# A change to a kernel

A Trainium2 kernel in Tile for eight cores. Each change is traced through the code before it is run; then its result is given, and at the end why.

## The inputs

From the reference program:

~~~python
kernel_name = 'mk_sandwich_d1_jaxref_r8_7156fe'
_drawn_inputs = setup_float32
def setup_float32(seed: int=0):
    np.random.seed(seed)
    _w = jnp.asarray
    def _L0_attn_setup():
        import jax, jax.numpy as jnp
        import numpy as np
        N_EMBD = 128
        N_HEAD = 16
        HEAD_SIZE = 64
        LN_EPS = 0.001
        key = jax.random.key(0)
        ks = jax.random.split(key, 7)
        B, S, D, H, E = (4, 256, N_EMBD, N_HEAD, HEAD_SIZE)
        x = jax.random.normal(ks[0], (B, S, D), dtype=jnp.float32)
        scale = 1.0 / np.sqrt(D)
        Wq = jax.random.normal(ks[1], (H, D, E), dtype=jnp.float32) * scale
        Wk = jax.random.normal(ks[2], (H, D, E), dtype=jnp.float32) * scale
        Wv = jax.random.normal(ks[3], (H, D, E), dtype=jnp.float32) * scale
        Wo = jax.random.normal(ks[4], (H * E, D), dtype=jnp.float32) * scale
        gamma = jnp.ones((D,), dtype=jnp.float32)
        beta = jnp.zeros((D,), dtype=jnp.float32)
        return {'x': x, 'Wq': Wq, 'Wk': Wk, 'Wv': Wv, 'Wo': Wo, 'gamma': gamma, 'beta': beta}
    _L0_attn_in = _L0_attn_setup()
    def _L0_ffn_setup():
        import jax, jax.numpy as jnp
        import numpy as np
        S, B, H, F, E, K = (256, 4, 128, 512, 8, 2)
        key = jax.random.key(0)
        k1, k2, k3, k4 = jax.random.split(key, 4)
        scale_h = 1.0 / np.sqrt(H)
        scale_f = 1.0 / np.sqrt(F)
        return {'x': jax.random.normal(k1, (S, B, H), dtype=jnp.float32), 'router_w': jax.random.normal(k2, (H, E), dtype=jnp.float32) * scale_h, 'w1': jax.random.normal(k3, (E, H, F), dtype=jnp.float32) * scale_h, 'w2': jax.random.normal(k4, (E, F, H), dtype=jnp.float32) * scale_f}
    _L0_ffn_in = _L0_ffn_setup()
    _d = {'L0_attn_x': _L0_attn_in['x'], 'L0_attn_Wq': _L0_attn_in['Wq'], 'L0_attn_Wk': _L0_attn_in['Wk'], 'L0_attn_Wv': _L0_attn_in['Wv'], 'L0_attn_Wo': _L0_attn_in['Wo'], 'L0_attn_gamma': _L0_attn_in['gamma'], 'L0_attn_beta': _L0_attn_in['beta'], 'L0_ffn_router_w': _L0_ffn_in['router_w'], 'L0_ffn_w1': _L0_ffn_in['w1'], 'L0_ffn_w2': _L0_ffn_in['w2']}
    _x0 = _d['L0_attn_x']
    _d['L0_attn_x'] = jax.random.normal(jax.random.fold_in(jax.random.key(0), 1), (16, 256, 128), dtype=_x0.dtype)
    del _x0
    return _d
def setup_float32(seed=0):
    import zlib
    import numpy as np
    out = dict(_drawn_inputs(seed))
    spreads = {'L0_attn_gamma': (1.0, 0.2), 'L0_attn_beta': (0.0, 0.1)}
    factors = {}
    for name, (base, spread) in spreads.items():
        noise = np.random.default_rng([zlib.crc32(name.encode()), seed]).standard_normal(out[name].shape)
        drawn = base * np.exp(spread * noise) if base else spread * noise
        out[name] = jnp.asarray(drawn.astype(out[name].dtype))
    for name, factor in factors.items():
        out[name] = (out[name] * factor).astype(out[name].dtype)
    return out
def setup_inputs():
    return {k: jnp.asarray(v).astype(jnp.bfloat16) for k, v in setup_float32(0).items()}
~~~

## The kernel

This version passes the check below. Parts that the changes do not touch are left out, as marked.

~~~python
from contextlib import ExitStack
import concourse.bass as bass
from concourse import mybir
from concourse.libnrt import get_dma_mask_from_physical, logical_to_physical_core_id, PhysicalAddress
from concourse.masks import make_identity
F32 = mybir.dt.float32
# ... lines 7 to 13 stand in the diff
    def __init__(self, name, engs, emit, deps, alloc, frees, ready, after, row):
        self.name, self.engs, self.emit, self.deps = name, engs, emit, deps
        self.alloc, self.frees, self.ready, self.after, self.row = alloc, frees, ready, after, row
class Graph:
    def __init__(self):
        self.nodes, self.by = [], {}
    def add(self, name, engs, emit, deps=(), alloc=(), frees=(), ready=0.0, after=(), row=False):
        node = Node(name, engs, emit, list(deps), list(alloc), list(frees), ready, list(after), row)
        self.nodes.append(node)
        self.by[name] = node
    def priorities(self):
        succ = {n.name: [] for n in self.nodes}
        for n in self.nodes:
            for d in n.deps:
                succ[d].append((n.name, CROSS))
            for d in n.after:
                succ[d].append((n.name, 0.0))
        prio = {}
        def path(name):
            stack = [name]
            while stack:
                top = stack[-1]
                todo = [x for x, _ in succ[top] if x not in prio]
# ... lines 37 to 40 left out
                dur = min(self.by[top].engs.values())
# ... lines 42 to 46 left out
    def order(self):
        prio = self.priorities()
        free_at = dict.fromkeys("PAVGS", 0.0)
        done, where, out = {}, {}, []
        slots = {tag: [0.0] * n for tag, n in NBUF.items()}
        held, left = {}, {}
        for n in self.nodes:
            for key in n.frees:
                left[key] = left.get(key, 0) + 1
        row_mode = False
        todo = list(self.nodes)
        while todo:
            options = {}
            for n in todo:
                if any(d not in done for d in n.deps):
                    continue
                start_buf = 0.0
                for tag, k in n.alloc:
# ... lines 65 to 67 left out
                for eng, dur in n.engs.items():
                    t = max(free_at[eng], n.ready, start_buf + (CROSS if start_buf else 0.0))
                    for d in n.deps:
                        t = max(t, done[d] + (SAME[eng] if where[d] == eng else CROSS))
                    if eng == "P" and n.row != row_mode:
                        dur = dur + 0.1
                    options.setdefault(eng, []).append((t, -prio[n.name], dur, n))
            best = None
            for eng, cands in options.items():
                first = min(c[0] for c in cands)
                cand = min((c for c in cands if c[0] <= first + 0.15), key=lambda c: (c[1], c[0]))
                others = [o for e2, cs in options.items() if e2 != eng for o in cs if o[3] is cand[3]]
                if any(o[0] + o[2] < cand[0] + cand[2] - 1e-9 for o in others):
# ... lines 81 to 93 left out
                    cand = min((c for c in rest if c[0] <= first + 0.15), key=lambda c: (c[1], c[0]))
# ... lines 95 to 100 left out
            if eng == "P":
                row_mode = n.row
            for tag, k in n.alloc:
                for _ in range(k):
                    i = slots[tag].index(min(slots[tag]))
                    slots[tag][i] = float("inf")
                    held.setdefault((tag, n.name), []).append(i)
            for tag, owner in n.frees:
# ... lines 109 to 111 left out
            out.append((t, len(out), eng, n))
        out.sort(key=lambda o: (o[0], o[1]))
# ... lines 114 to 116 left out
def kernel(tc, ins, outs):
    nc = tc.nc
    out = outs[0]
    x = ins["L0_attn_x"]
    with ExitStack() as es:
# ... lines 122 to 130 stand in the diff
        wv = const.tile([128, 16, 64], BF, name="wv")
        wo = const.tile([128, 8, 128], BF, name="wo")
        gam = const.tile([128, 128], BF, name="gam")
        bet = const.tile([128, 128], BF, name="bet")
        rwb = const.tile([128, 8], BF, name="rwb")
        rw = const.tile([128, 8], F32, name="rw")
        w1 = const.tile([128, 8, 512], BF, name="w1")
        w2 = const.tile([128, 8, 4, 128], BF, name="w2")
        ident = const.tile([128, 128], BF, name="ident")
# ... lines 140 to 158 left out
                out=w2[:, e : e + 4, :, :],
                in_=ins["L0_ffn_w2"][e : e + 4, :, :].rearrange("e (p c) d -> p e c d", p=128),
            )
        nc.scalar.preload_act_table(ACTF.Exp)
# ... lines 163 to 169 stand in the diff
        make_identity(nc, ident[:])
        v65 = const.tile([128, 4, 16, 65], BF, name="v65")
        nc.gpsimd.memset(v65[:, :, :, 64:65], 1.0)
        xnb = const.tile([128, 4, 128], BF, name="xnb")
        xn = const.tile([128, 4, 128], F32, name="xn")
        xT = const.tile([128, 4, 128], BF, name="xT")
        rall = const.tile([128, 16, 4], F32, name="rall")
        heads = [const.tile([128, 8, 2, 128], BF, name=f"heads{b}") for b in range(2)]
# ... lines 178 to 185 stand in the diff
        xtTs = [const.tile([128, 2, 128], BF, name=f"xtT_{b}") for b in range(2)]
        T = {}
        def evac(eng, dst, src):
            if eng == "A":
                nc.scalar.copy(dst, src)
            else:
                nc.vector.tensor_copy(dst, src)
        def ln_nodes(g, key, src, eps, deps, ready=(0.0, 0.0), split=False):
            mv = const.tile([128, 2, 2], F32, name=f"mv_{key}")
            rs = const.tile([128, 2], F32, name=f"rs_{key}")
            st = const.tile([128, 2, 6], F32, name=f"st_{key}")
            T[key + "mv"], T[key + "rs"] = mv, rs
            def bn(i):
                return lambda e: nc.vector.bn_stats(out=st[:, i, :], in_=src()[:, i, :])
            def ag(i):
                return lambda e: nc.vector.bn_aggr(out=mv[:, i, :], in_=st[:, i, :])
            for i in range(2):
                g.add(f"{key}BN{i}", {"V": 0.202}, bn(i), [deps[i]] if deps else [], ready=ready[i])
            for i in range(2):
                g.add(f"{key}AG{i}", {"V": 0.075}, ag(i), [f"{key}BN{i}"])
            for i, part in enumerate((slice(0, 1), slice(1, 2)) if split else (slice(0, 2),)):
                n = part.stop - part.start
                def ep(e, part=part):
                    eng = nc.vector if e == "V" else nc.gpsimd
                    eng.tensor_scalar(out=rs[:, part], in0=mv[:, part, 1], scalar1=eps, scalar2=None, op0=ALU.add)
                def pw(e, part=part, n=n):
                    nc.gpsimd.tensor_tensor(out=rs[:, part], in0=rs[:, part], in1=mhalf[:, 0:n], op=ALU.pow)
                g.add(f"{key}EP{i}", {"G": 0.08}, ep, [f"{key}AG{i}"] if split else [f"{key}AG0", f"{key}AG1"])
                g.add(f"{key}PW{i}", {"G": 0.505 if split else 0.664}, pw, [f"{key}EP{i}"])
            T[key + "PW"] = [f"{key}PW0", f"{key}PW{int(split)}"]
        def x_nodes(g, b):
            key = f"x{b}"
            ln_nodes(g, key, lambda: x_sb[:, 2 * b : 2 * b + 2, :], 1e-5, None, ready=((11.1, 11.1), (11.6, 11.6))[b])
            mv, rs = T[key + "mv"], T[key + "rs"]
            def nb(i):
                n = 2 * b + i
                return lambda e: nc.vector.tensor_scalar(
                    out=xnb[:, n, :], in0=x_sb[:, n, :], scalar1=mv[:, i, 0:1], scalar2=rs[:, i : i + 1], op0=ALU.subtract, op1=ALU.mult
                )
            def nf(i):
                n = 2 * b + i
                return lambda e: nc.gpsimd.tensor_scalar(
                    out=xn[:, n, :], in0=x_sb[:, n, :], scalar1=mv[:, i, 0:1], scalar2=rs[:, i : i + 1], op0=ALU.subtract, op1=ALU.mult
                )
            for i in range(2):
# ... lines 231 to 263 stand in the diff
        def qk_evac(u, e):
            qk = T[f"qk{u}"] = work.tile([128, 2, 256], BF, name="qk", bufs=NBUF["qk"])
            evac(e, qk[:], T.pop(f"pq{u}")[:])
        def normalise(u, e):
            b, p = divmod(u, 8)
            if e == "A":
                for st in range(2):
                    for j in range(2):
                        nc.scalar.activation(
                            heads[b][:, p, st, 64 * j : 64 * j + 64],
                            T[f"a{u}"][:, st, j, 0:64],
                            ACTF.Copy,
                            scale=rall[:, u, 2 * st + j : 2 * st + j + 1],
                        )
                return
            nc.vector.tensor_tensor(
                out=heads[b][:, p, :, :].rearrange("p a (j e) -> p (a j) e", e=64),
                in0=T[f"a{u}"][:, :, :, 0:64].rearrange("p a j e -> p (a j) e"),
                in1=rall[:, u, :].unsqueeze(2).to_broadcast([128, 4, 64]),
                op=ALU.mult,
            )
        def reciprocal(u):
# ... lines 286 to 303 stand in the diff
                        r = slice(64 * j, 64 * j + 64)
                        nc.tensor.matmul(
                            ss[j][:, lo:hi], lhsT=qk[r, 1, 128 * c : 128 * c + 128], rhs=qk[r, 0, 128 * c : 256], start=True, stop=True
                        )
            def ex(j):
                def emit(e):
                    if j == 0:
                        T[f"pe{u}"] = work.tile([128, 2, 3, 128], BF, name="pe", bufs=NBUF["pe"])
                    nc.scalar.activation(
                        T[f"pe{u}"][:, j, :, :].rearrange("p c s -> p (c s)"), T[f"s{u}"][j][:], ACTF.Exp, scale=0.125
                    )
                return emit
            def causal(e):
# ... lines 317 to 322 left out
                    fill=0.0,
                    base=0,
                    channel_multiplier=-1,
# ... lines 326 to 340 stand in the diff
                f"AV{u}",
# ... lines 342 to 366 stand in the diff
            z = const.tile([128, 2, 128], F32, name=f"z_{b}")
            x1 = const.tile([128, 2, 128], F32, name=f"x1_{b}")
            xt = const.tile([128, 2, 128], F32, name=f"xt_{b}")
            xtTf = const.tile([128, 2, 128], F32, name=f"xtTf_{b}")
            small8 = {n: const.tile([128, 2, 8], F32, name=f"{n}_{b}") for n in ("m8", "d", "sel", "t", "u", "e")}
            m8, d, sel, t, u, ee = (small8[n] for n in ("m8", "d", "sel", "t", "u", "e"))
            sm = const.tile([128, 2], F32, name=f"sm_{b}")
            gt = gates[b]
# ... lines 375 to 388 stand in the diff
                def zg(e, i=i):
# ... lines 390 to 396 stand in the diff
                        out=z[:, i, :], in0=z[:, i, :], scalar=T[k + "yrs"][:, i : i + 1], in1=bet[:], op0=ALU.mult, op1=ALU.add
                    )
                g.add(f"{k}ZB{i}", {"V": 0.263}, zb, [f"{k}ZG{i}", T[k + "yPW"][i]])
            ln_nodes(g, k + "z", lambda: z, 1e-5, [k + "ZB0", k + "ZB1"], split=b == 1)
            for i in range(2):
                def zc(e, i=i):
                    (nc.vector if e == "V" else nc.gpsimd).tensor_scalar(out=z[:, i, :], in0=z[:, i, :], scalar1=T[k + "zmv"][:, i, 0:1], scalar2=None, op0=ALU.subtract)
                g.add(f"{k}ZC{i}", {"V": 0.196, "G": 0.763}, zc, [f"{k}zAG{i}"])
            for i in range(2):
                def x1_(e, i=i):
                    nc.vector.scalar_tensor_tensor(
                        out=x1[:, i, :], in0=z[:, i, :], scalar=T[k + "zrs"][:, i : i + 1], in1=x_sb[:, 2 * b + i, :], op0=ALU.mult, op1=ALU.add
                    )
                def perm(e, i=i):
                    for j in range(2):
                        nc.sync.dma_start(out=x1ps[b][64 * i : 64 * i + 64, j, :], in_=x1[j::2, i, :])
                g.add(f"{k}X1{i}", {"V": 0.263}, x1_, [f"{k}ZC{i}", T[k + "zPW"][i]])
                g.add(f"{k}PM{i}", {"S": 1.2}, perm, [f"{k}X1{i}"])
            ln_nodes(g, k + "w", lambda: x1, 1e-5, [k + "X10", k + "X11"], split=b == 1)
            for i in range(2):
                def xt_(e, i=i):
                    (nc.vector if e == "V" else nc.gpsimd).tensor_scalar(
# ... lines 419 to 421 left out
                        scalar2=T[k + "wrs"][:, i : i + 1],
                        op0=ALU.subtract,
                        op1=ALU.mult,
# ... lines 425 to 445 stand in the diff
                for i in range(2):
                    nc.vector.max(out=m8[:, i, :], in_=T[k + "lg"][:, i, :])
            def diff(e):
# ... lines 449 to 458 stand in the diff
                (0.169, lambda e: nc.vector.reciprocal(u[:], u[:])),
                (0.085, lambda e: nc.vector.scalar_tensor_tensor(out=ee[:], in0=t[:], scalar=1.0, in1=u[:], op0=ALU.add, op1=ALU.mult)),
                (0.085, lambda e: nc.vector.reduce_sum(sm[:], ee[:], axis=mybir.AxisListType.X)),
                (0.081, lambda e: nc.vector.reciprocal(sm[:], sm[:])),
                (0.085, lambda e: nc.vector.tensor_tensor(out=ee[:], in0=ee[:], in1=sel[:], op=ALU.mult)),
                (0.085, lambda e: nc.vector.tensor_tensor(out=gt[:], in0=ee[:], in1=sm[:].unsqueeze(2).to_broadcast([128, 2, 8]), op=ALU.mult)),
            ]
            last = k + "TH"
            for n, (dur, emit) in enumerate(steps):
                g.add(f"{k}G{n}", {"V": dur}, emit, [last] + ([k + "SEL"] if n == 5 else []))
                last = f"{k}G{n}"
        def ffn_nodes(g, b, table):
            acc = accs[b]
            for e_ in range(8):
                k = 8 * b + e_
# ... lines 474 to 480 stand in the diff
                def act(h, k=k):
                    def emit(e):
                        if h == 0:
                            T[f"hid{k}"] = work.tile([128, 4, 256], BF, name="hid", bufs=NBUF["hid"])
                        nc.scalar.activation(T[f"hid{k}"][:, 2 * h : 2 * h + 2, :], T.pop(f"hp{k}{h}")[:], ACTF.Gelu_apprx_tanh)
                    return emit
                def down(i, k=k, ex=e_):
# ... lines 488 to 494 stand in the diff
                    return emit
                def comb(i, k=k, ex=e_):
                    def emit(e):
                        gs = gates[b][:, i, ex : ex + 1]
                        o = T[f"o{k}"]
                        if ex == 0:
                            nc.vector.tensor_scalar(out=acc[:, i, :], in0=o[:, i, :], scalar1=gs, scalar2=None, op0=ALU.mult)
                        else:
                            nc.vector.scalar_tensor_tensor(
                                out=acc[:, i, :], in0=o[:, i, :], scalar=gs, in1=acc[:, i, :], op0=ALU.mult, op1=ALU.add
# ... lines 505 to 518 stand in the diff
                        f"DN{k}{i}",
# ... lines 520 to 526 stand in the diff
                for i in range(2):
                    g.add(
                        f"CB{k}{i}",
# ... lines 530 to 536 stand in the diff
            ln_nodes(g, k, lambda: acc, 1e-5, [f"CB{8 * b + 7}0", f"CB{8 * b + 7}1"], split=b == 1)
            for i in range(2):
                def fc(e, i=i):
                    nc.vector.tensor_scalar(out=f[:, i, :], in0=acc[:, i, :], scalar1=T[k + "mv"][:, i, 0:1], scalar2=None, op0=ALU.subtract)
                g.add(f"{k}FC{i}", {"V": 0.196}, fc, [f"{k}AG{i}"])
# ... lines 542 to 548 stand in the diff
            c = const.tile([128, 64], F32, name="c_ok")
# ... lines 550 to 556 stand in the diff
                {"V": 0.1},
                lambda e: nc.vector.tensor_scalar(out=c[:], in0=r, scalar1=1e-25, scalar2=None, op0=ALU.is_ge),
                [f"R{u}" for u in range(16)],
            )
            g.add(
                "FB",
                {"V": 0.135},
                lambda e: nc.vector.scalar_tensor_tensor(out=c[:], in0=r, scalar=1e25, in1=c[:], op0=ALU.is_le, op1=ALU.mult),
# ... lines 565 to 577 stand in the diff
        x_nodes(g, 1)
        for b in range(2):
            for half in range(2):
                for n in range(2):
                    v_nodes(g, 2 * b + n, half)
            for p in range(8):
                unit_nodes(g, 8 * b + p)
        GROUPS = ([(0, 4), (4, 2), (6, 2)], [(8, 4), (12, 2), (14, 2)])
# ... lines 586 to 593 stand in the diff
            lambda e: nc.scalar.preload_act_table(ACTF.Gelu_apprx_tanh),
            [f"E{u}{j}" for u in range(16) for j in range(2)],
        )
        for b in range(2):
            for u0, n in GROUPS[b]:
                head_nodes(g, u0, n)
            chain_nodes(g, b, [u0 for u0, n in GROUPS[b]])
# ... lines 601 to 606 stand in the diff
                print("ND %.2f %s %s" % (t_, eng, node.name))
                node.emit(eng)
                if node.name == "DN151":
                    bad = nc.values_load(flag[0:1, 0:1], min_val=0, max_val=1)
        def safe_attention():
            for b in range(2):
                for p in range(8):
                    un = 8 * b + p
# ... lines 615 to 626 stand in the diff
                            nc.gpsimd.affine_select(
                                out=ss[:, 0:w],
                                in_=ss[:, 0:w],
                                pattern=[[-1, w]],
# ... lines 631 to 633 left out
                                channel_multiplier=1,
                            )
                            nm = small.tile([128, 1], F32, name="nm")
                            nc.vector.reduce_max(nm[:], ss[:, 0:w], axis=mybir.AxisListType.X)
# ... lines 638 to 644 stand in the diff
                            nc.vector.tensor_copy(pT[:, 0 : i + 1, :], pt[:, 0 : i + 1, :])
                            for c in range(i + 1):
                                nc.tensor.matmul(
                                    a[:, i, j, :], lhsT=pT[:, c, :], rhs=v65[:, 2 * b + c, 2 * p + j, :], start=(c == 0), stop=(c == i)
                                )
                    reciprocal(un)
                    normalise(un, "V")
        with tc.If(bad > 0, preferred_fallthrough_block=False):
            safe_attention()
            redo = Graph()
            for name in ("ID", "x0NF0", "x0NF1", "x1NF0", "x1NF1"):
                redo.by[name] = g.by[name]
            for b in range(2):
                for u0, n in GROUPS[b]:
                    head_nodes(redo, u0, n)
                chain_nodes(redo, b, [u0 for u0, n in GROUPS[b]])
# ... lines 661 to 688 stand in the diff
~~~

## The check

Each version is built for the chip and then run in the instruction-level simulator with its race detector on. The run must end, and the outputs must be finite and agree with the reference within bounds. A version can fail by a data race, a semaphore race, a deadlock, NaN or inf, wrong values, a read of memory that it has not written, or a refusal by the build. The simulator fills memory that was never written with NaN and refuses most reads of bytes that still belong to an earlier tile. Tile gives a tile its slot at its first write; tiles of one tag take their slots in the order in which the code first writes them, while other ready work may be reordered; a deadlock over slots is found when the kernel is built.

## Change 1, to the kernel above

~~~diff
--- before.py
+++ after.py
@@ -7,7 +7,7 @@
 BF = mybir.dt.bfloat16
 ALU = mybir.AluOpType
 ACTF = mybir.ActivationFunctionType
-NBUF = {"s": 3, "a": 2, "q": 3, "pe": 8, "qk": 10, "hid": 4}
+NBUF = {"p": 8, "pe": 8, "qk": 10, "hid": 4}
 CROSS = 0.19
 SAME = {"P": 0.0, "A": 0.1, "V": 0.13, "G": 0.1, "S": 0.0}
 class Node:
@@ -122,9 +122,7 @@
         const = es.enter_context(tc.tile_pool(name="const", bufs=1))
         work = es.enter_context(tc.tile_pool(name="work", bufs=2))
         small = es.enter_context(tc.tile_pool(name="small", bufs=4))
-        ps_s = es.enter_context(tc.tile_pool(name="ps_s", bufs=NBUF["s"], space=bass.MemoryType.PSUM))
-        ps_a = es.enter_context(tc.tile_pool(name="ps_a", bufs=NBUF["a"], space=bass.MemoryType.PSUM))
-        ps_q = es.enter_context(tc.tile_pool(name="ps_q", bufs=NBUF["q"], space=bass.MemoryType.PSUM))
+        psum = es.enter_context(tc.tile_pool(name="psum", bufs=NBUF["p"], space=bass.MemoryType.PSUM))
         x_sb = const.tile([128, 4, 128], BF, name="x_sb")
         wq = const.tile([128, 16, 64], BF, name="wq")
         wk = const.tile([128, 16, 64], BF, name="wk")
@@ -163,7 +161,7 @@
         warm = const.tile([128, 512], BF, name="warm")
         nc.vector.memset(warm[:], 0.0)
         for _ in range(10):
-            pw = ps_q.tile([128, 512], F32, name="pw", tag="q")
+            pw = psum.tile([128, 512], F32, name="pw", tag="p")
             nc.tensor.matmul(pw[:], lhsT=warm[:, 0:128], rhs=warm[:], start=True, stop=True)
         mhalf = const.tile([128, 4], F32, name="mhalf")
         nc.gpsimd.memset(mhalf[:], -0.5)
@@ -178,8 +176,12 @@
         hTs = [const.tile([128, 8, 2, 128], BF, name=f"hT{b}") for b in range(2)]
         ones = const.tile([128, 1], F32, name="ones")
         flag = const.tile([1, 1], mybir.dt.int32, name="flag")
-        every = const.tile([128, 8, 512], BF, name="every")
-        x2 = const.tile([128, 2, 2, 128], BF, name="x2")
+        x2s = [const.tile([128, 258 - 2 * b], BF, name=f"x2_{b}") for b in range(2)]
+        ev0 = const.tile([128, 8, 258], BF, name="ev0")
+        ev1 = const.tile([128, 8, 256], BF, name="ev1")
+        redone = const.tile([128, 8, 256], BF, name="redone")
+        anybad = const.tile([1, 1], F32, name="anybad")
+        anybad_i = const.tile([1, 1], mybir.dt.int32, name="anybad_i")
         accs = [const.tile([128, 2, 128], F32, name=f"acc_{b}") for b in range(2)]
         gates = [const.tile([128, 2, 8], F32, name=f"g_{b}") for b in range(2)]
         x1ps = [const.tile([128, 2, 128], F32, name=f"x1p_{b}") for b in range(2)]
@@ -231,33 +233,33 @@
                 g.add(f"{key}NB{i}", {"V": 0.223}, nb(i), [T[key + "PW"][i]])
                 g.add(f"{key}NF{i}", {"G": 0.763}, nf(i), [T[key + "PW"][i]])
             def tr(e):
-                pt = T["pt"] = ps_q.tile([128, 2, 128], BF, name="pt", tag="q")
+                pt = T["pt"] = psum.tile([128, 2, 128], BF, name="pt", tag="p")
                 for i in range(2):
                     nc.tensor.transpose(pt[:, i, :], xnb[:, 2 * b + i, :], ident[:])
-            g.add(f"{key}TR", {"P": 0.14}, tr, [f"{key}NB0", f"{key}NB1"], alloc=[("q", 1)])
+            g.add(f"{key}TR", {"P": 0.14}, tr, [f"{key}NB0", f"{key}NB1"], alloc=[("p", 1)])
             g.add(
                 f"{key}XT",
                 {"V": 0.198, "A": 0.28},
                 lambda e: evac(e, xT[:, 2 * b : 2 * b + 2, :], T.pop("pt")[:]),
                 [f"{key}TR"],
-                frees=[("q", f"{key}TR")],
+                frees=[("p", f"{key}TR")],
             )
         def v_nodes(g, n, half):
             key = f"v{n}{half}"
             def mm(e):
-                pv = T[key] = ps_q.tile([128, 8, 64], F32, name="pv", tag="q")
+                pv = T[key] = psum.tile([128, 8, 64], F32, name="pv", tag="p")
                 nc.tensor.matmul(pv[:], lhsT=xT[:, n, :], rhs=wv[:, half * 8 : half * 8 + 8, :], start=True, stop=True)
-            g.add(key, {"P": 0.263}, mm, [f"x{n // 2}XT"], alloc=[("q", 1)], ready=(14.0, 16.1)[half])
+            g.add(key, {"P": 0.263}, mm, [f"x{n // 2}XT"], alloc=[("p", 1)], ready=(14.0, 16.1)[half])
             g.add(
                 key + "E",
                 {"A": 0.478, "V": 0.598},
                 lambda e: evac(e, v65[:, n, half * 8 : half * 8 + 8, 0:64], T.pop(key)[:]),
                 [key],
-                frees=[("q", key)],
+                frees=[("p", key)],
             )
         def qk_mm(u):
             b, p = divmod(u, 8)
-            pq = T[f"pq{u}"] = ps_q.tile([128, 2, 256], F32, name="pq", tag="q")
+            pq = T[f"pq{u}"] = psum.tile([128, 2, 256], F32, name="pq", tag="p")
             rhs = xT[:, 2 * b : 2 * b + 2, :]
             nc.tensor.matmul(pq[:, 0, :], lhsT=wq[:, 2 * p : 2 * p + 2, :], rhs=rhs, start=True, stop=True)
             nc.tensor.matmul(pq[:, 1, :], lhsT=wk[:, 2 * p : 2 * p + 2, :], rhs=rhs, start=True, stop=True)
@@ -286,18 +288,18 @@
             nc.vector.reciprocal(rall[:, u, :], T[f"a{u}"][:, :, :, 64].rearrange("p a j -> p (a j)"))
         def unit_nodes(g, u):
             b, p = divmod(u, 8)
-            g.add(f"QK{u}", {"P": 0.263}, lambda e: qk_mm(u), [f"x{b}XT"], alloc=[("q", 1)], ready=14.0 if p < 4 else 15.5)
+            g.add(f"QK{u}", {"P": 0.263}, lambda e: qk_mm(u), [f"x{b}XT"], alloc=[("p", 1)], ready=14.0 if p < 4 else 15.5)
             g.add(
                 f"QKE{u}",
                 {"A": 0.478, "V": 0.598},
                 lambda e: qk_evac(u, e),
                 [f"QK{u}"],
                 alloc=[("qk", 1)],
-                frees=[("q", f"QK{u}")],
+                frees=[("p", f"QK{u}")],
             )
             def sc(e):
                 qk = T[f"qk{u}"]
-                ss = T[f"s{u}"] = [ps_s.tile([128, 384], F32, name="s", tag="s") for _ in range(2)]
+                ss = T[f"s{u}"] = [psum.tile([128, 384], F32, name="s", tag="p") for _ in range(2)]
                 for c in range(2):
                     lo, hi = (0, 256) if c == 0 else (256, 384)
                     for j in range(2):
@@ -326,15 +328,15 @@
                 )
             def av(e):
                 pe = T[f"pe{u}"]
-                a = T[f"a{u}"] = ps_a.tile([128, 2, 2, 65], F32, name="a", tag="a")
+                a = T[f"a{u}"] = psum.tile([128, 2, 2, 65], F32, name="a", tag="p")
                 for j in range(2):
                     h = 2 * p + j
                     nc.tensor.matmul(a[:, 0, j, :], lhsT=pe[:, j, 0, :], rhs=v65[:, 2 * b, h, :], start=True, stop=True)
                     nc.tensor.matmul(a[:, 1, j, :], lhsT=pe[:, j, 1, :], rhs=v65[:, 2 * b, h, :], start=True, stop=False)
                     nc.tensor.matmul(a[:, 1, j, :], lhsT=pe[:, j, 2, :], rhs=v65[:, 2 * b + 1, h, :], start=False, stop=True)
-            g.add(f"S{u}", {"P": 0.2}, sc, [f"QKE{u}"], alloc=[("s", 2)], frees=[("qk", f"QKE{u}")], row=True)
-            g.add(f"E{u}0", {"A": 0.371}, ex(0), [f"S{u}"], alloc=[("pe", 1)], frees=[("s", f"S{u}")])
-            g.add(f"E{u}1", {"A": 0.371}, ex(1), [f"S{u}", f"E{u}0"], frees=[("s", f"S{u}")])
+            g.add(f"S{u}", {"P": 0.2}, sc, [f"QKE{u}"], alloc=[("p", 2)], frees=[("qk", f"QKE{u}")], row=True)
+            g.add(f"E{u}0", {"A": 0.371}, ex(0), [f"S{u}"], alloc=[("pe", 1)], frees=[("p", f"S{u}")])
+            g.add(f"E{u}1", {"A": 0.371}, ex(1), [f"S{u}", f"E{u}0"], frees=[("p", f"S{u}")])
             g.add(f"C{u}", {"G": 0.579}, causal, [f"E{u}0", f"E{u}1"])
             h = p // 4
             g.add(
@@ -342,25 +344,25 @@
                 {"P": 0.21},
                 av,
                 [f"C{u}", f"v{2 * b}{h}E", f"v{2 * b + 1}{h}E"],
-                alloc=[("a", 1)],
+                alloc=[("p", 1)],
                 frees=[("pe", f"E{u}0")],
             )
             g.add(f"R{u}", {"V": 0.09}, lambda e: reciprocal(u), [f"AV{u}"])
-            g.add(f"N{u}", {"V": 0.335, "A": 0.46}, lambda e: normalise(u, e), [f"R{u}"], frees=[("a", f"AV{u}")])
+            g.add(f"N{u}", {"V": 0.335, "A": 0.46}, lambda e: normalise(u, e), [f"R{u}"], frees=[("p", f"AV{u}")])
         def head_nodes(g, u, n):
             b, c = divmod(u, 8)
             def tr(e):
-                ph = T[f"ph{u}"] = ps_q.tile([128, n, 2, 128], BF, name="ph", tag="q")
+                ph = T[f"ph{u}"] = psum.tile([128, n, 2, 128], BF, name="ph", tag="p")
                 for p in range(n):
                     for st in range(2):
                         nc.tensor.transpose(ph[:, p, st, :], heads[b][:, c + p, st, :], ident[:])
-            g.add(f"HT{u}", {"P": 0.132 * n}, tr, [f"N{u + k}" for k in range(n)], alloc=[("q", 1)])
+            g.add(f"HT{u}", {"P": 0.132 * n}, tr, [f"N{u + k}" for k in range(n)], alloc=[("p", 1)])
             g.add(
                 f"HTE{u}",
                 {"V": 0.065 + 0.133 * n, "A": 0.05 + 0.214 * n},
                 lambda e: evac(e, hTs[b][:, c : c + n, :, :], T.pop(f"ph{u}")[:]),
                 [f"HT{u}"],
-                frees=[("q", f"HT{u}")],
+                frees=[("p", f"HT{u}")],
             )
         def chain_nodes(g, b, groups):
             k = f"c{b}"
@@ -375,14 +377,14 @@
             def wo_mm(i):
                 def emit(e):
                     if i == 0:
-                        T[k + "y"] = ps_q.tile([128, 2, 128], F32, name="y", tag="q")
+                        T[k + "y"] = psum.tile([128, 2, 128], F32, name="y", tag="p")
                     y = T[k + "y"][:, i, :]
                     nc.tensor.matmul(y, lhsT=identf[:], rhs=xn[:, 2 * b + i, :], start=True, stop=False)
                     for p in range(8):
                         nc.tensor.matmul(y, lhsT=hTs[b][:, p, i, :], rhs=wo[:, p, :], start=False, stop=(p == 7))
                 return emit
             evs = [f"HTE{u0}" for u0 in groups]
-            g.add(k + "WO0", {"P": 0.75}, wo_mm(0), evs + [f"x{b}NF0", "ID"], alloc=[("q", 1)])
+            g.add(k + "WO0", {"P": 0.75}, wo_mm(0), evs + [f"x{b}NF0", "ID"], alloc=[("p", 1)])
             g.add(k + "WO1", {"P": 0.75}, wo_mm(1), evs + [f"x{b}NF1", k + "WO0"])
             ln_nodes(g, k + "y", lambda: T[k + "y"], 1e-3, [k + "WO0", k + "WO1"], split=b == 1)
             for i in range(2):
@@ -390,7 +392,7 @@
                     nc.vector.scalar_tensor_tensor(
                         out=z[:, i, :], in0=T[k + "y"][:, i, :], scalar=T[k + "ymv"][:, i, 0:1], in1=gam[:], op0=ALU.subtract, op1=ALU.mult
                     )
-                g.add(f"{k}ZG{i}", {"V": 0.263}, zg, [f"{k}yAG{i}"], frees=[("q", k + "WO0")])
+                g.add(f"{k}ZG{i}", {"V": 0.263}, zg, [f"{k}yAG{i}"], frees=[("p", k + "WO0")])
             for i in range(2):
                 def zb(e, i=i):
                     nc.vector.scalar_tensor_tensor(
@@ -425,21 +427,21 @@
                     )
                 def tr(e, i=i):
                     if i == 0:
-                        T[k + "ptx"] = ps_q.tile([128, 2, 128], F32, name="ptx", tag="q")
+                        T[k + "ptx"] = psum.tile([128, 2, 128], F32, name="ptx", tag="p")
                     nc.tensor.transpose(T[k + "ptx"][:, i, :], xt[:, i, :], identf[:])
                 g.add(f"{k}XT{i}", {"V": 0.256, "G": 0.763}, xt_, [T[k + "wPW"][i]])
-                g.add(f"{k}TR{i}", {"P": 0.213}, tr, [f"{k}XT{i}"] + ([k + "TR0"] if i else []), alloc=[] if i else [("q", 1)])
+                g.add(f"{k}TR{i}", {"P": 0.213}, tr, [f"{k}XT{i}"] + ([k + "TR0"] if i else []), alloc=[] if i else [("p", 1)])
             g.add(k + "XB", {"V": 0.331, "A": 0.264}, lambda e: evac(e, xtTs[b][:], T[k + "ptx"][:]), [k + "TR0", k + "TR1"])
             g.add(
                 k + "XF",
                 {"A": 0.264, "V": 0.331},
                 lambda e: evac(e, xtTf[:], T[k + "ptx"][:]),
                 [k + "XB"],
-                frees=[("q", k + "TR0")],
+                frees=[("p", k + "TR0")],
             )
             xtTi = xtTf[:].rearrange("p n s -> p (n s)").rearrange("p (s i) -> p s i", i=2)
             def lg_mm(e):
-                lg = T[k + "lg"] = ps_q.tile([128, 2, 8], F32, name="lg", tag="q")
+                lg = T[k + "lg"] = psum.tile([128, 2, 8], F32, name="lg", tag="p")
                 for i in range(2):
                     nc.tensor.matmul(lg[:, i, :], lhsT=xtTi[:, :, i], rhs=rw[:], start=True, stop=True)
             def top8(e):
@@ -449,10 +451,10 @@
                 nc.vector.tensor_tensor(out=d[:], in0=T[k + "lg"][:], in1=m8[:, :, 0:1].to_broadcast([128, 2, 8]), op=ALU.subtract)
             def pick(e):
                 nc.vector.tensor_tensor(out=sel[:], in0=T[k + "lg"][:], in1=m8[:, :, 1:2].to_broadcast([128, 2, 8]), op=ALU.is_ge)
-            g.add(k + "LG", {"P": 0.45}, lg_mm, [k + "XF"], alloc=[("q", 1)])
+            g.add(k + "LG", {"P": 0.45}, lg_mm, [k + "XF"], alloc=[("p", 1)])
             g.add(k + "M8", {"V": 0.15}, top8, [k + "LG"])
-            g.add(k + "D", {"V": 0.085}, diff, [k + "M8"], frees=[("q", k + "LG")])
-            g.add(k + "SEL", {"V": 0.085}, pick, [k + "M8"], frees=[("q", k + "LG")])
+            g.add(k + "D", {"V": 0.085}, diff, [k + "M8"], frees=[("p", k + "LG")])
+            g.add(k + "SEL", {"V": 0.085}, pick, [k + "M8"], frees=[("p", k + "LG")])
             g.add(k + "TH", {"A": 0.107}, lambda e: nc.scalar.activation(t[:], d[:], ACTF.Tanh, scale=0.5), [k + "D"])
             steps = [
                 (0.077, lambda e: nc.vector.tensor_scalar(out=u[:], in0=t[:], scalar1=-1.0, scalar2=1.0, op0=ALU.mult, op1=ALU.add)),
@@ -474,7 +476,7 @@
                 def up(h, k=k, ex=e_):
                     def emit(e):
                         w1e = w1[:, ex, :].rearrange("p (f c) -> p f c", c=4)
-                        hp = T[f"hp{k}{h}"] = ps_s.tile([128, 2, 256], F32, name="hp", tag="s")
+                        hp = T[f"hp{k}{h}"] = psum.tile([128, 2, 256], F32, name="hp", tag="p")
                         for c in range(2):
                             nc.tensor.matmul(hp[:, c, :], lhsT=w1e[:, :, 2 * h + c], rhs=xtTs[b][:], start=True, stop=True)
                     return emit
@@ -488,7 +490,7 @@
                     def emit(e):
                         hid = T[f"hid{k}"][:].rearrange("p c (s i) -> p c s i", i=2)
                         if i == 0:
-                            T[f"o{k}"] = ps_a.tile([128, 2, 128], F32, name="o", tag="a")
+                            T[f"o{k}"] = psum.tile([128, 2, 128], F32, name="o", tag="p")
                         o = T[f"o{k}"]
                         for c in range(4):
                             nc.tensor.matmul(o[:, i, :], lhsT=hid[:, c, :, i], rhs=w2[:, ex, c, :], start=(c == 0), stop=(c == 3))
@@ -505,14 +507,14 @@
                             )
                     return emit
                 for h in range(2):
-                    g.add(f"UP{k}{h}", {"P": 0.263}, up(h), [f"c{b}XB"], alloc=[("s", 1)], after=[f"UP{k}0"] if h else [f"DN{k - 2}1"] if k > 1 else [])
+                    g.add(f"UP{k}{h}", {"P": 0.263}, up(h), [f"c{b}XB"], alloc=[("p", 1)], after=[f"UP{k}0"] if h else [f"DN{k - 2}1"] if k > 1 else [])
                     g.add(
                         f"GE{k}{h}",
                         {"A": 0.478},
                         act(h),
                         [f"UP{k}{h}"] + table + ([f"GE{k}0"] if h else []),
                         alloc=[] if h else [("hid", 1)],
-                        frees=[("s", f"UP{k}{h}")],
+                        frees=[("p", f"UP{k}{h}")],
                     )
                 for i in range(2):
                     g.add(
@@ -520,7 +522,7 @@
                         {"P": 0.27},
                         down(i),
                         [f"GE{k}0", f"GE{k}1"] + ([f"DN{k}0"] if i else []),
-                        alloc=[] if i else [("a", 1)],
+                        alloc=[] if i else [("p", 1)],
                         frees=[("hid", f"GE{k}0")],
                         after=[] if i else ([f"UP{k + 1}1"] if k < 15 else []) + ([f"CB{k - 2}1"] if k > 1 else []),
                     )
@@ -530,7 +532,7 @@
                         {"V": 0.263},
                         comb(i),
                         [f"DN{k}{i}", f"c{b}G6"] + ([f"CB{k - 1}{i}"] if e_ else []),
-                        frees=[("a", f"DN{k}0")],
+                        frees=[("p", f"DN{k}0")],
                     )
             f = const.tile([128, 2, 128], F32, name=f"f_{b}")
             k = f"f{b}"
@@ -542,7 +544,7 @@
             for i in range(2):
                 def res(e, i=i):
                     nc.vector.scalar_tensor_tensor(
-                        out=x2[:, b, i, :], in0=f[:, i, :], scalar=T[k + "rs"][:, i : i + 1], in1=x1ps[b][:, i, :], op0=ALU.mult, op1=ALU.add
+                        out=x2s[b][:, 128 * i : 128 * i + 128], in0=f[:, i, :], scalar=T[k + "rs"][:, i : i + 1], in1=x1ps[b][:, i, :], op0=ALU.mult, op1=ALU.add
                     )
                 g.add(f"{k}X2{i}", {"V": 0.263}, res, [f"{k}FC{i}", T[k + "PW"][i], f"c{b}PM{i}"])
         def flag_nodes(g):
@@ -550,7 +552,7 @@
             n = const.tile([128, 1], F32, name="n_ok")
             r = rall[:].rearrange("p u k -> p (u k)")
             def count(e):
-                pn = T["pn"] = ps_q.tile([1, 1], F32, name="pn", tag="q")
+                pn = T["pn"] = psum.tile([1, 1], F32, name="pn", tag="p")
                 nc.tensor.matmul(pn[:], lhsT=n[:], rhs=ones[:], start=True, stop=True)
             g.add(
                 "FA",
@@ -565,13 +567,22 @@
                 ["FA"],
             )
             g.add("FC", {"V": 0.135}, lambda e: nc.vector.reduce_sum(n[:], c[:], axis=mybir.AxisListType.X), ["FB"])
-            g.add("FD", {"P": 0.1}, count, ["FC"], alloc=[("q", 1)])
+            g.add("FD", {"P": 0.1}, count, ["FC"], alloc=[("p", 1)])
             g.add(
                 "FE",
                 {"V": 0.065},
                 lambda e: nc.vector.tensor_scalar(out=flag[:], in0=T["pn"][:], scalar1=8191.5, scalar2=None, op0=ALU.is_lt),
                 ["FD"],
-                frees=[("q", "FD")],
+                frees=[("p", "FD")],
+            )
+            g.add(
+                "FF",
+                {"V": 0.065},
+                lambda e: nc.vector.tensor_scalar(
+                    out=x2s[0][0:1, 256:258].bitcast(F32), in0=T["pn"][:], scalar1=8191.5, scalar2=None, op0=ALU.is_lt
+                ),
+                ["FD"],
+                frees=[("p", "FD")],
             )
         g = Graph()
         x_nodes(g, 0)
@@ -586,8 +597,6 @@
         table = ["TL"]
         g.add("ID", {"G": 0.23}, lambda e: nc.gpsimd.tensor_copy(identf[:], ident[:]), ready=20.0)
         g.add("RW", {"G": 0.13}, lambda e: nc.gpsimd.tensor_copy(rw[:], rwb[:]), ready=20.0)
-        for r in range(8):
-            g.add(f"EV{r}", {"G": 0.43}, lambda e, r=r: nc.gpsimd.memset(every[:, r, :], 0.0), ready=20.0)
         g.add(
             "TL",
             {"A": 1.283},
@@ -601,6 +610,31 @@
             ffn_nodes(g, b, table)
         flag_nodes(g)
         g.by["c0LG"].deps.append("RW")
+        def arms(send, receive):
+            for arm in tc.SwitchCoreId([mybir.EngineType.Pool, mybir.EngineType.SP]):
+                rank, node = arm.logical % 8, arm.pa.node_id
+                home = PhysicalAddress.from_phys(logical_to_physical_core_id(arm.logical - rank, node), node_id=node)
+                if rank:
+                    mask = get_dma_mask_from_physical(arm.pa.phys, home.phys)
+                    send(dict(pid=home.pnc, routing_id=home.rid, dma_engine_mask=mask), rank)
+                else:
+                    srcs = [logical_to_physical_core_id(arm.logical + r, node) for r in range(1, 8)]
+                    cc.wait_entry_barrier(synchronizes=[])
+                    receive(sum(bin(get_dma_mask_from_physical(src, home.phys)).count("1") for src in srcs))
+        outv = out[:, :, :].rearrange("(r b) (p i) d -> b p r (i d)", r=8, i=2)
+        def send_first(e):
+            def send(to, rank):
+                cc.remote_dma(ev0[:, rank, :], x2s[0][:], remote_sem=cc.sems[0], **to)
+            def receive(total):
+                cc.wait_inc(cc.sems[0], total, acquire=[ev0[:]])
+                nc.sync.dma_start(out=outv[0, :, 0, :], in_=x2s[0][:, 0:256])
+                nc.sync.dma_start(out=outv[0, :, 1:8, :], in_=ev0[:, 1:8, 0:256])
+            arms(send, receive)
+        g.add("SEND", {"G": 0.6}, send_first, ["f0X20", "f0X21", "FF"])
+        g.by["DN150"].deps.append("FE")
+        nc.vector.memset(x2s[0][:, 256:258], 0.0)
+        nc.vector.memset(ev0[0:1, :, 256:258], 0.0)
+        cc = es.enter_context(tc.collective(replica_groups=[list(range(8))], shared_outs=[ev0[:], ev1[:], redone[:]], sems=3))
         with tc.manual_schedule():
             nc.gpsimd.memset(ones[:], 1.0)
             for t_, _, eng, node in g.order():
@@ -615,12 +649,12 @@
                     qk_mm(un)
                     qk_evac(un, "V")
                     qk = T[f"qk{un}"]
-                    a = T[f"a{un}"] = ps_a.tile([128, 2, 2, 65], F32, name="a", tag="a")
+                    a = T[f"a{un}"] = psum.tile([128, 2, 2, 65], F32, name="a", tag="p")
                     for j in range(2):
                         r = slice(64 * j, 64 * j + 64)
                         for i in range(2):
                             w = 128 * (i + 1)
-                            s = ps_s.tile([128, 256], F32, name="s_safe", tag="s")
+                            s = psum.tile([128, 256], F32, name="s_safe", tag="p")
                             nc.tensor.matmul(s[:, 0:w], lhsT=qk[r, 0, 128 * i : w], rhs=qk[r, 1, 0:w], start=True, stop=True)
                             ss = work.tile([128, 256], F32, name="ss")
                             nc.vector.tensor_scalar(out=ss[:, 0:w], in0=s[:, 0:w], scalar1=0.125, scalar2=None, op0=ALU.mult)
@@ -638,7 +672,7 @@
                             nc.vector.tensor_scalar(out=nm[:], in0=nm[:], scalar1=-1.0, scalar2=None, op0=ALU.mult)
                             pr = work.tile([128, 256], BF, name="pr")
                             nc.scalar.activation(pr[:, 0:w], ss[:, 0:w], ACTF.Exp, bias=nm[:, 0:1])
-                            pt = ps_q.tile([128, 2, 128], BF, name="pt", tag="q")
+                            pt = psum.tile([128, 2, 128], BF, name="pt", tag="p")
                             for c in range(i + 1):
                                 nc.tensor.transpose(pt[:, c, :], pr[:, 128 * c : 128 * c + 128], ident[:])
                             pT = work.tile([128, 2, 128], BF, name="pT")
@@ -661,28 +695,19 @@
                 ffn_nodes(redo, b, [])
             for node in redo.nodes:
                 node.emit(next(iter(node.engs)))
-        mine = x2[:].rearrange("p b i d -> p (b i d)")
-        with tc.collective(replica_groups=[list(range(8))], shared_outs=[every[:]], sems=1) as cc:
-            (recv,) = cc.sems
-            for arm in tc.SwitchCoreId([mybir.EngineType.Pool]):
-                rank = arm.logical % 8
-                home = PhysicalAddress.from_phys(
-                    logical_to_physical_core_id(arm.logical - rank, arm.pa.node_id), node_id=arm.pa.node_id
-                )
-                if rank:
-                    mask = get_dma_mask_from_physical(arm.pa.phys, home.phys)
-                    cc.remote_dma(
-                        every[:, rank, :], mine, remote_sem=recv, pid=home.pnc, routing_id=home.rid, dma_engine_mask=mask
-                    )
-                else:
-                    cc.wait_entry_barrier(synchronizes=[])
-                    total = 0
-                    for r in range(1, 8):
-                        src = logical_to_physical_core_id(arm.logical + r, arm.pa.node_id)
-                        total += bin(get_dma_mask_from_physical(src, home.phys)).count("1")
-                    cc.wait_inc(recv, total, acquire=[every[:]])
-        nc.vector.tensor_copy(every[:, 0, :], mine)
-        nc.sync.dma_start(
-            out=out[:, :, :].rearrange("(r b) (p i) d -> p r b (i d)", r=8, i=2),
-            in_=every[:].rearrange("p r (b f) -> p r b f", b=2),
-        )
+        nc.vector.reduce_max(anybad[:], ev0[0:1, :, 256:258].bitcast(F32), axis=mybir.AxisListType.XY)
+        nc.vector.tensor_tensor(out=anybad[:], in0=anybad[:], in1=x2s[0][0:1, 256:258].bitcast(F32), op=ALU.max)
+        nc.vector.tensor_scalar(out=anybad_i[:], in0=anybad[:], scalar1=0.5, scalar2=None, op0=ALU.is_gt)
+        again = nc.values_load(anybad_i[0:1, 0:1], engines=[mybir.EngineType.Pool, mybir.EngineType.SP], min_val=0, max_val=1)
+        def send(to, rank):
+            cc.remote_dma(ev1[:, rank, :], x2s[1][:], remote_sem=cc.sems[1], **to)
+            cc.remote_dma(redone[:, rank, :], x2s[0][:, 0:256], remote_sem=cc.sems[2], **to)
+        def receive(total):
+            cc.wait_inc(cc.sems[1], total, acquire=[ev1[:]])
+            cc.wait_inc(cc.sems[2], total, acquire=[redone[:]])
+            nc.sync.dma_start(out=outv[1, :, 0, :], in_=x2s[1][:])
+            nc.sync.dma_start(out=outv[1, :, 1:8, :], in_=ev1[:, 1:8, :])
+            with tc.If(again > 0, preferred_fallthrough_block=False):
+                nc.sync.dma_start(out=outv[0, :, 0, :], in_=x2s[0][:, 0:256])
+                nc.sync.dma_start(out=outv[0, :, 1:8, :], in_=redone[:, 1:8, :])
+        arms(send, receive)
~~~

### Trace

1. Hunks in order.
- NBUF: tags s (3), a (2), q (3) become one tag p (8). Three PSUM pools become `psum`.
- `every` and `x2` give way to `x2s[0]` [128,258], `x2s[1]` [128,256], `ev0` [128,8,258], `ev1`, `redone` [128,8,256], `anybad`, `anybad_i`.
- Every PSUM tile, `alloc` and `frees` is renamed to p.
- `res` writes `x2s[b]`.
- New node FF writes a flag into `x2s[0][0:1, 256:258]`.
- The EV memsets go.
- `arms`, `send_first` and node SEND are new. DN150 gains dependency FE. Two memsets are added, and the collective opens earlier with three semaphores.
- The safe path uses p.
- The tail has `again`, two sends, two waits and a conditional rewrite.

2. PSUM space. The eight slots take one bank each. Among the largest tiles are `pq` [128,2,256] F32 and `hp`, 2048 bytes; `ph` with n=4 in BF is 4·2·128·2 = 2048. All fit, 8 of 8 banks. The ten `pw` tiles are only written, so each is released after its matmul and the ninth reuses a bank.

3. Does every tile's last reader appear in `frees`? `y`: BN, AG, then ZG0 and ZG1 free. `ptx`: XB precedes XF, which frees. `lg`: M8 precedes D and SEL, both of which free. `a`: R precedes N. `o`: CB0 and CB1. `s`: E0 and E1. `pn`: FE and FF, two frees on one allocation, the same form as CB on `o`. The model starts an allocator at `start_buf + CROSS` after the release, and emission is sorted by start, so releases are emitted before the allocation that needs them. Live tiles never exceed eight. The exact bookkeeping is in left-out lines.

4. Can the shared tag lock the list scheduler in attention? QK tiles wait in p for a qk slot. There are 16 units and 10 qk slots, so at most 6 QK tiles are stuck. Two p slots remain, and v, AV and HT tiles all free themselves without another p slot. S needs exactly two, so S can proceed.

5. Can UP tiles lock it? `order` tests only `n.deps`; `after` enters only priorities. GE waits on TL, which waits on every E. UP of batch 0 needs c0XB, behind all batch-0 normalises and a long serial chain. If UP took every slot before the last S of batch 1, S would never get two. Under the old tags UP also shared tag s with S and had only three slots, and that ordered correctly. Timing here changes, however. ACT needs 16·0.742 = 11.9 µs for all E; batch 0 takes about half, and the chain (two WO at 0.75, three norms, and so on) exceeds the remaining 6 µs. S also has a much longer path to the end than UP. No blocking appears, though the exact times cannot be formed.

6. FFN steady state. Suppose UP00 to UP31 hold 8 slots. GE00 frees one, and UP40 may take it. GE01 frees another; DN00 and UP41 compete at nearly equal times. DN00 precedes UP20 in the priority graph through DN01, so it has the higher priority and takes it. DN01 then frees hid 0. Each later k repeats: two frees, one UP, one DN, with `o` returned by CB. The state with 4 hid live and 8 UP blocked is not reached. In `redo`, emission is UP, GE, UP, GE, DN, CB, with few live tiles. In `safe_attention`, `a`, `s` and `pt` coexist, three or so.

7. The flag. `x2s[0][0:1, 256:258].bitcast(F32)` starts at byte 512, 4-byte aligned, giving [1,1]. In `ev0` the step is 258 BF = 129 F32 and the offset 128 F32, giving [1,8,1]; reduction over XY gives [1,1]. `nc.vector.memset(x2s[0][:, 256:258], 0.0)` covers all partitions before FF, so the 258-column send reads no unwritten bytes: columns 0 to 255 come from f0X20 and f0X21, both dependencies of SEND. FF reads one PSUM operand, with an SBUF output, which is legal.

8. Is `ev0` written before the `reduce_max`? Row 0, columns 256:258 of all eight ranks are memset. On rank 0, ranks 1 to 7 are overwritten by arrivals, covered by `acquire=[ev0[:]]`. Slot 0 stays 0, and its own flag is added by the max with `x2s[0]`. Peers read zeros. The memset is traced before `tc.collective(... shared_outs=[ev0[:], ...])`, so entry readiness can depend on it.

9. Removed EV memsets: who now reads unsent bytes? Rank 0 reads `ev0[:, 1:8, 0:256]`, `ev1[:, 1:8, :]` and `redone[:, 1:8, :]`, all sent, and takes slot 0 from `x2s`. Peers read only the memset flags. Peers no longer write `out`; formerly they wrote their own rows at rank 0's place with zeros elsewhere, so their copies were not a full result even in the passing version.

10. Semaphores. `sems[0]`, `[1]` and `[2]` each serve one send per peer and one wait for `total`, so no two sends of one peer share a count. A peer running ahead into its second sends cannot satisfy the first wait.

11. Does rank 0's Pool wait in SEND close a cycle? Later Pool nodes such as f1PW stand behind it. Peers reach SEND without data from rank 0, needing only entry readiness, which follows early memsets. The wait ends. SP's store from `ev0` waits on the acquired data and delays only later SP work.

12. `wait_entry_barrier` now runs twice on rank 0 in one collective. Whether a second wait is idempotent is not visible; the Trainium skill does not say. This remains open, as does a core switch inside the manual schedule.

13. Source reuse: `redo` rewrites `x2s[0]` after the first send reads it. Both are tracked accesses to one tile, traced in order, so the write follows the send. The `outv[0]` rewrites follow the first stores the same way and do not run when `again` is 0. `outv` maps "b p r (i d)" and `x2s` holds i·128+d, so shapes and order match: [128,256] and [128,7,256].

14. `again` is loaded on Pool and SP, the two engines of the arm that uses it. `bad` is loaded at DN151, now behind FE through DN150. SBUF: 9,216 bytes go and about 13.3 KiB come, small growth.

15. Weighing: no certain fault follows from the printed lines. The riskiest new access is the `reduce_max` over `ev0`, closed by its row-0 memset and `acquire=[ev0[:]]`. Residual risk is a hang or refusal from the repeated entry barrier or the shared slots. The forecast is a pass.

Verdict before the run: it passes the check (chance of passing: 70 in 100).

### Result

The version passed the check.

## Why change 1 passed

A near version read memory that it had not written, or went out of bounds:

~~~text
concourse.bass_interp.WorkerFailure: Worker process crashed during simulation: 1 (exit code 1), 2 (exit code 1), 3 (exit code 1), 4 (exit code 1), 5 (exit code 1), 6 (exit code 1), 7 (exit code 1), 8 (exit code 1)
Worker 1 raised RuntimeError: Attempt to read data for sbuf tensor flag_175 (id: 31) accessed memory that's uninitialized
(The other workers' errors are in this exception's `raised`, and on stderr.)
~~~

From that version to this one (the hunks that bear on the fault; 5 others are left out):

~~~diff
--- before.py
+++ after.py
@@ -600,4 +611,29 @@
         flag_nodes(g)
         g.by["c0LG"].deps.append("RW")
+        def arms(send, receive):
+            for arm in tc.SwitchCoreId([mybir.EngineType.Pool, mybir.EngineType.SP]):
+                rank, node = arm.logical % 8, arm.pa.node_id
+                home = PhysicalAddress.from_phys(logical_to_physical_core_id(arm.logical - rank, node), node_id=node)
+                if rank:
+                    mask = get_dma_mask_from_physical(arm.pa.phys, home.phys)
+                    send(dict(pid=home.pnc, routing_id=home.rid, dma_engine_mask=mask), rank)
+                else:
+                    srcs = [logical_to_physical_core_id(arm.logical + r, node) for r in range(1, 8)]
+                    cc.wait_entry_barrier(synchronizes=[])
+                    receive(sum(bin(get_dma_mask_from_physical(src, home.phys)).count("1") for src in srcs))
+        outv = out[:, :, :].rearrange("(r b) (p i) d -> b p r (i d)", r=8, i=2)
+        def send_first(e):
+            def send(to, rank):
+                cc.remote_dma(ev0[:, rank, :], x2s[0][:], remote_sem=cc.sems[0], **to)
+            def receive(total):
+                cc.wait_inc(cc.sems[0], total, acquire=[ev0[:]])
+                nc.sync.dma_start(out=outv[0, :, 0, :], in_=x2s[0][:, 0:256])
+                nc.sync.dma_start(out=outv[0, :, 1:8, :], in_=ev0[:, 1:8, 0:256])
+            arms(send, receive)
+        g.add("SEND", {"G": 0.6}, send_first, ["f0X20", "f0X21", "FF"])
+        g.by["DN150"].deps.append("FE")
+        nc.vector.memset(x2s[0][:, 256:258], 0.0)
+        nc.vector.memset(ev0[0:1, :, 256:258], 0.0)
+        cc = es.enter_context(tc.collective(replica_groups=[list(range(8))], shared_outs=[ev0[:], ev1[:], redone[:]], sems=3))
         with tc.manual_schedule():
             nc.gpsimd.memset(ones[:], 1.0)
~~~

The place that could most easily have broken is the host-order read of `flag`: `if node.name == "DN151":` is followed by `bad = nc.values_load(flag[0:1, 0:1], ...)`. That read must be emitted after FE, which writes `flag`.

In the passing kernel no dependency joined FE to DN151. FD took its PSUM slot from tag q, which the FFN nodes did not use, so the schedule could place FE early. With one tag p, FD competes with the UP and DN tiles. In the near version FD leads only to FE, and FE to no later node, so their priority is low.

The near version had the shared tag, but not `g.by["DN150"].deps.append("FE")`. Its message names `flag_175` as uninitialized memory, so the load came before FE's write. That FD was starved of slots is likely; its schedule is not printed.

Here DN150 depends on FE, and DN151 depends on DN150 through `[f"DN{k}0"] if i else []`. `order` accepts a node only when its deps are done and sorts by start time, so FE is emitted before the load on every schedule. The rule comes from the code and the message: Tile by itself does not make a read traced before its writer wait for it. The new flag columns are likewise memset before FF, SEND and the `reduce_max`.

On a chip. No chip run of this version is shown, and a pass in the simulator leaves that open.

The trace in hindsight. The forecast was right. Step 14 decided it: "`bad` is loaded at DN151, now behind FE through DN150". It gave this one clause, and step 15 ranked the `reduce_max` as riskier.

Step 11 is false in "Later Pool nodes such as f1PW stand behind it": `cc.wait_inc` by default executes nothing and holds no engine; later accesses to `ev0` wait.

Step 14's "about 13.3 KiB come" is wrong: 1,028 + 4,128 + 4,096 + 4,096 + 8 = 13,356 bytes, about 13.0 KiB.

The pass settles, for the build and simulator, step 12's repeated `wait_entry_barrier` and the core switch inside the manual schedule, and the slot doubts of steps 4 to 6. Step 3 rested partly on left-out bookkeeping, and step 5 on estimated times.

To carry over. When PSUM tags are merged under a priority-ordered emission, check that each value loaded at a fixed node has its writer among that node's dependencies, because an order that held only through a separate pool's free slots can disappear.
